# A change to a kernel

A Trainium2 kernel in Tile for eight cores. Each change is traced through the code before it is run; then its result is given, and at the end why.

## The reference

~~~python
import numpy as np
import jax
import jax.numpy as jnp
def _softmax(x, axis=-1):
    return jax.nn.softmax(x, axis=axis)
def _gelu(x):
    return jax.nn.gelu(x, approximate=True)
def _silu(x):
    return jax.nn.silu(x)
def _sigmoid(x):
    return jax.nn.sigmoid(x)
def _layernorm(x, axis=-1, eps=1e-05):
    m = jnp.mean(x, axis=axis, keepdims=True)
    v = jnp.var(x, axis=axis, keepdims=True)
    return (x - m) / jnp.sqrt(v + eps)
def _scatter_add(tgt, idx, src, axis=0):
    return tgt.at[idx].add(src)
def _segment_sum(src, seg, n):
    return jax.ops.segment_sum(src, seg, n)
kernel_name = 'mk_adj_resnorm_d2_adj_r2_0d8848'
def setup_float32(seed: int=0):
    np.random.seed(seed)
    _w = jnp.asarray
    def _rec_inputs():
        import jax
        import jax.numpy as jnp
        _gk = jax.random.key(0)
        x = -0.0005207 + 1.001 * jax.random.normal(jax.random.fold_in(_gk, 1), (4096, 128), jnp.float32)
        _a = jax.random.bernoulli(jax.random.fold_in(_gk, 2), 0.00195312, (4096, 4096))
        _a = jnp.logical_or(_a, jnp.swapaxes(_a, -1, -2))
        _a = jnp.logical_or(_a, jnp.eye(4096, dtype=bool))
        _af = _a.astype(jnp.float32)
        _af = _af * jax.random.uniform(jax.random.fold_in(_gk, 3), (4096, 4096), jnp.float32, 0.05, 5.41998)
        adj = _af
        return (x, adj)
    x, adj = _rec_inputs()
    def _L0_gnn_setup():
        import jax, jax.numpy as jnp
        import numpy as np
        N = 4096
        C = 128
        key = jax.random.key(0)
        k1, k2, k3 = jax.random.split(key, 3)
        x = jax.random.normal(k1, (N, C), dtype=jnp.float32)
        evals = jax.random.uniform(k2, (N,), dtype=jnp.float32)
        evecs = jax.random.normal(k3, (N, N), dtype=jnp.float32)
        t = jnp.ones((1,), dtype=jnp.float32)
        return {'x': x, 'evals': evals, 'evecs': evecs, 't': t}
    _L0_gnn_all = _L0_gnn_setup()
    _L0_gnn_in = {k: v for k, v in _L0_gnn_all.items() if k in ('evals', 't')}
    del _L0_gnn_all
    def _L1_gnn_setup():
        import jax, jax.numpy as jnp
        import numpy as np
        N = 4096
        F_IN = 128
        F_OUT = 128
        key = jax.random.key(0)
        k1, k2, k3, k4 = jax.random.split(key, 4)
        x = jax.random.normal(k1, (N, F_IN), dtype=jnp.float32)
        adj = jax.random.uniform(k2, (N, N), dtype=jnp.float32)
        bound = 1.0 / np.sqrt(F_IN)
        W = jax.random.uniform(k3, (F_OUT, F_IN), minval=-bound, maxval=bound, dtype=jnp.float32)
        b = jax.random.uniform(k4, (F_OUT,), minval=-bound, maxval=bound, dtype=jnp.float32)
        return {'x': x, 'adj': adj, 'W': W, 'b': b}
    _L1_gnn_all = _L1_gnn_setup()
    _L1_gnn_in = {k: v for k, v in _L1_gnn_all.items() if k in ('W', 'b')}
    del _L1_gnn_all
    return {'x': x, 'adj': adj, 'L0_gnn_evals': _L0_gnn_in['evals'], 'L0_gnn_t': _L0_gnn_in['t'], 'L1_gnn_W': _L1_gnn_in['W'], 'L1_gnn_b': _L1_gnn_in['b']}
def reference_float32(x, adj, L0_gnn_evals, L0_gnn_t, L1_gnn_W, L1_gnn_b):
    import jax
    import jax.numpy as jnp
    def _L0_gnn_ref(x, evals, evecs, t):
        import jax, jax.numpy as jnp
        import numpy as np
        N = 4096
        C = 128
        t_eff = jnp.clip(t[0], 1e-08, None)
        x_spec = jnp.einsum('nk,nc->kc', evecs, x)
        coefs = jnp.exp(-evals * t_eff)[:, None]
        out = jnp.einsum('nk,kc->nc', evecs, coefs * x_spec)
        return out
    def _L1_gnn_ref(x, adj, W, b):
        import jax, jax.numpy as jnp
        import numpy as np
        N = 4096
        F_IN = 128
        F_OUT = 128
        rowsum = adj.sum(axis=1)
        d_inv_sqrt = jnp.power(rowsum, -0.5)
        d_inv_sqrt = jnp.where(jnp.isinf(d_inv_sqrt), 0.0, d_inv_sqrt)
        adj_norm = d_inv_sqrt[:, None] * adj * d_inv_sqrt[None, :]
        h = adj_norm @ x
        return h @ W.T + b
    x = _layernorm(x + _L0_gnn_ref(x, L0_gnn_evals, adj, L0_gnn_t), axis=-1)
    x = _layernorm(x + _L1_gnn_ref(x, adj, L1_gnn_W, L1_gnn_b), axis=-1)
    return x
_drawn_inputs = setup_float32
def setup_float32(seed=0):
    import zlib
    import numpy as np
    out = dict(_drawn_inputs(seed))
    spreads = {}
    factors = {}
    for name, (base, spread) in spreads.items():
        noise = np.random.default_rng([zlib.crc32(name.encode()), seed]).standard_normal(out[name].shape)
        drawn = base * np.exp(spread * noise) if base else spread * noise
        out[name] = jnp.asarray(drawn.astype(out[name].dtype))
    for name, factor in factors.items():
        out[name] = (out[name] * factor).astype(out[name].dtype)
    return out
def setup_inputs():
    return {k: jnp.asarray(v).astype(jnp.bfloat16) for k, v in setup_float32(0).items()}
def reference(**inputs):
    out = reference_float32(**{k: v.astype(jnp.float32) for k, v in inputs.items()})
    return jax.tree.map(lambda v: v.astype(jnp.bfloat16), out)
~~~

## The kernel

This version passes the check below.

~~~python
import concourse.bass as bass
import concourse.tile as tile
from concourse import mybir
from concourse.replica_groups import get_cc_xor_peer_info
F32 = mybir.dt.float32
BF16 = mybir.dt.bfloat16
ACTF = mybir.ActivationFunctionType
ALU = mybir.AluOpType
AX = mybir.AxisListType
EIGHT = ("core_a", "core_b", "hbm")
GROUPS = [list(range(8))]
def input_shard_spec():
    return {
        "adj": (None, EIGHT),
        "L0_gnn_evals": (EIGHT,),
    }
def kernel(tc, ins, outs):
    nc = tc.nc
    adj, x = ins["adj"], ins["x"]
    evals, t_in, W, b = ins["L0_gnn_evals"], ins["L0_gnn_t"], ins["L1_gnn_W"], ins["L1_gnn_b"]
    out = outs[0]
    pid = nc.sync.partition_id()
    with (
        tc.tile_pool(name="const", bufs=1) as const,
        tc.tile_pool(name="big", bufs=1) as big,
        tc.tile_pool(name="small", bufs=4) as small,
        tc.tile_pool(name="psum", bufs=1, space=bass.MemoryType.PSUM) as ps,
    ):
        A = [big.tile([128, 4, 512], BF16, name=f"A{r}") for r in range(8)]
        AT = [big.tile([128, 2, 4, 128], F32, name=f"AT{r}") for r in range(8)]
        X = [big.tile([128, 2, 4, 128], BF16, name=f"X{i}") for i in range(4)]
        send1 = [big.tile([128, 8, 130], BF16, name=f"send1_{q}") for q in range(4)]
        recv1 = [big.tile([128, 9, 130], BF16, name=f"recv1_{q}") for q in range(4)]
        PIECES = [(0, 0, 128), (1, 0, 128), (2, 0, 128), (3, 0, 64), (3, 64, 128)]
        GATHER_SEM = [9, 9, 10, 11]
        BANK_DESTS = [4, 4, 4, 8, 4]
        send2 = [big.tile([128, 8, hi - lo], BF16, name=f"send2_{i}") for i, (q, lo, hi) in enumerate(PIECES)]
        recv2 = [big.tile([128, 8, 128], BF16, name=f"recv2_{q}") for q in range(4)]
        fin = [big.tile([128, 128], BF16, name=f"fin{q}") for q in range(4)]
        every = [big.tile([128, 8, 2, 128], BF16, name=f"every{g}") for g in range(2)]
        ident = const.tile([128, 128], F32, name="ident")
        identb = const.tile([128, 128], BF16, name="identb")
        warm = const.tile([128, 512], BF16, name="warm")
        ev = const.tile([128, 4], BF16, name="ev")
        tt = const.tile([128, 1], BF16, name="tt")
        bb = const.tile([128, 128], BF16, name="bb")
        Wt = const.tile([128, 128], BF16, name="Wt")
        WT = const.tile([128, 128], BF16, name="WT")
        nt = const.tile([128, 1], F32, name="nt")
        coef = const.tile([128, 4], F32, name="coef")
        sq = const.tile([128, 1], F32, name="sq")
        epsb = const.tile([128, 1], F32, name="epsb")
        z = const.tile([128, 4, 130], BF16, name="z")
        sc = [const.tile([128, 4], F32, name=f"sc{q}") for q in range(4)]
        dx = [const.tile([128, 128], BF16, name=f"dx{q}") for q in range(4)]
        xs = [const.tile([128, 128], BF16, name=f"xs{q}") for q in range(4)]
        def load_x(r):
            nc.sync.dma_start(
                out=X[r // 2][:, r % 2].rearrange("p (g e) c -> p g (e c)", g=2),
                in_=x[512 * r : 512 * r + 512, :].rearrange("(g p e) c -> p g (e c)", g=2, p=128),
            )
        def load_a(r, g0, g1):
            nc.sync.dma_start(
                out=A[r][:, 2 * g0 : 2 * g1].rearrange("p (g e) k -> p g (e k)", e=2),
                in_=adj[512 * r + 256 * g0 : 512 * r + 256 * g1, :].rearrange("(g p e) k -> p g (e k)", p=128, e=2),
            )
        def ATb(r):
            return AT[r][:].rearrange("k g q p -> k (g q p)").bitcast(BF16).rearrange("k (g q p e) -> k g q p e", g=2, q=4, e=2)
        def bank(tag, bufs, name):
            return ps.tile([128, 512], F32, name=name, tag=tag, bufs=bufs)
        with tc.manual_schedule():
            for r in range(8):
                load_a(r, 0, 1)
                load_x(r)
                if r < 7:
                    load_a(r, 1, 2)
                else:
                    for e in range(2):
                        nc.sync.dma_start(
                            out=A[7][:, 2 + e, :], in_=adj[3840:4096, :].rearrange("(p e) k -> e p k", e=2)[e]
                        )
                if r == 1:
                    nc.sync.dma_start(out=ev[:].rearrange("p (g e) -> p g e", g=2), in_=evals[:].rearrange("(g p e) -> p g e", g=2, p=128))
                    nc.sync.dma_start(out=tt[:], in_=t_in[:].unsqueeze(0).to_broadcast([128, 1]))
            nc.sync.dma_start(out=Wt[:], in_=W[:, :])
            for q in range(4):
                nc.sync.dma_start(
                    out=recv1[q][:, 8, 0:128],
                    in_=x[bass.ds(pid * 512 + 256 * (q // 2), 256), :].rearrange("(p e) c -> e p c", e=2)[q % 2],
                )
            nc.sync.dma_start(out=bb[:], in_=b[:].unsqueeze(0).to_broadcast([128, 128]))
            nc.vector.memset(warm[:], 0.0)
            nc.gpsimd.memset(ident[:], 0.0)
            nc.gpsimd.affine_select(
                out=ident[:], in_=ident[:], compare_op=ALU.not_equal, fill=1.0, base=0,
                pattern=[[-1, 128]], channel_multiplier=1,
            )
            nc.vector.memset(epsb[:], 1e-5)
            nc.vector.memset(z[:, :, 128:130], 1.0)
            for q in range(4):
                nc.gpsimd.memset(send1[q][:, :, 128:130], 0.0)
                nc.gpsimd.memset(recv1[q][:, 8, 128:130], 0.0)
            nc.vector.tensor_copy(out=identb[:], in_=ident[:])
            wm = bank("a", 3, "wm")
            for i in range(5):
                nc.tensor.matmul(wm[:], lhsT=warm[:, 0:128], rhs=warm[:], start=True, stop=True)
            y = [bank("y", 2, f"y{g}") for g in range(2)]
            def transposes(r, h):
                tp = bank("a", 3, "tp")
                for j in range(4):
                    g, q = j // 2, 2 * h + j % 2
                    nc.tensor.transpose(
                        tp[:, 128 * j : 128 * j + 128], A[r][:].bitcast(F32)[:, q, 128 * g : 128 * g + 128], ident[:]
                    )
                nc.vector.tensor_copy(
                    out=AT[r][:, :, 2 * h : 2 * h + 2, :], in_=tp[:].rearrange("k (g q p) -> k g q p", g=2, q=2)
                )
            def s1(r, h):
                for q in (2 * h, 2 * h + 1):
                    for kq in range(4):
                        g, e = kq // 2, kq % 2
                        nc.tensor.matmul(
                            y[g][:, 128 * e : 128 * e + 128],
                            lhsT=A[r][:, q, 256 * g + e : 256 * g + 256 : 2],
                            rhs=X[r // 2][:, r % 2, q, :],
                            start=(r == 0 and q == 0 and e == 0),
                            stop=(r == 7 and q == 3),
                            skip_group_check=True,
                        )
            for r in range(7):
                for h in range(2):
                    transposes(r, h)
                    s1(r, h)
                if r == 3:
                    nc.vector.tensor_scalar(out=nt[:], in0=tt[:], scalar1=1e-8, scalar2=-1.0, op0=ALU.max, op1=ALU.mult)
                    nc.scalar.activation(out=coef[:], in_=ev[:], func=ACTF.Exp, scale=nt[:, 0:1])
                    nc.scalar.activation(out=sq[:], in_=epsb[:], func=ACTF.Sqrt)
            s1(7, 0)
            s1(7, 1)
            nc.vector.tensor_tensor(
                out=z[:, 0:2, 0:128], in0=y[0][:, 0:256].rearrange("p (e c) -> p e c", e=2),
                in1=coef[:, 0:2].unsqueeze(2).to_broadcast([128, 2, 128]), op=ALU.mult,
            )
            for e in range(2):
                nc.scalar.activation(
                    out=z[:, 2 + e, 0:128], in_=y[1][:, 128 * e : 128 * e + 128], func=ACTF.Copy, scale=coef[:, 2 + e : 3 + e]
                )
            transposes(7, 0)
            transposes(7, 1)
            def s2(q, i):
                r0, r1 = ((0, 3), (3, 6), (6, 8))[i]
                o = bank("o", 3, "o")
                for r in range(r0, r1):
                    for kq in range(4):
                        nc.tensor.matmul(
                            o[:, 129 * (r - r0) : 129 * (r - r0) + 129],
                            lhsT=ATb(r)[:, kq // 2, q, :, kq % 2], rhs=z[:, kq, 0:129],
                            start=(kq == 0), stop=(kq == 3),
                        )
                nc.scalar.copy(
                    out=send1[q][:, r0:r1, 0:129], in_=o[:, 0 : 129 * (r1 - r0)].rearrange("p (r c) -> p r c", c=129)
                )
            def exchange1(q):
                inc = cc.remote_dma_broadcast_einops(recv1[q][:, 0:8, :], send1[q][:], remote_sem=cc.sems[q], rearrange="R p S f -> S p R f")
                cc.wait_inc(cc.sems[q], inc, acquire=[recv1[q][:, 0:8, :]])
            L, N = {}, {}
            def ln1_sum(q, lo=0, hi=129):
                if q != 1:
                    red = L[q][0] if q in L else const.tile([128, 129], F32, name=f"red{q}")
                    nc.vector.tensor_reduce(
                        out=red[:, lo:hi], in_=recv1[q][:, :, lo:hi].rearrange("p s c -> p c s"), axis=AX.X, op=ALU.add
                    )
                else:
                    red = bank("y", 2, "redp")
                    for s in range(9):
                        nc.tensor.matmul(red[:, 0:129], lhsT=identb[:], rhs=recv1[q][:, s, 0:129], start=(s == 0), stop=(s == 8))
                L[q] = (red,) if lo else (red[:, 0:128], red[:, 128:129])
            def ln1_bn(q):
                u, rsum = L[q]
                st = small.tile([128, 6], F32, name="st")
                nc.vector.bn_stats(out=st[:], in_=u)
                L[q] = (u, rsum, st)
            def ln1_nz(q, eng):
                rsum = L[q][0][:, 128:129] if len(L[q]) == 1 else L[q][1]
                nz = const.tile([128, 1], F32, name=f"nz{q}")
                eng.tensor_scalar(out=nz[:], in0=rsum, scalar1=0.0, scalar2=1e30, op0=ALU.is_equal, op1=ALU.mult)
                eng.tensor_tensor(out=nz[:], in0=nz[:], in1=rsum, op=ALU.add)
                N[q] = nz
            def ln1_stats(q):
                u, rsum, st = L[q]
                nz = N[q]
                mv = const.tile([128, 2], F32, name=f"mv{q}")
                nc.vector.bn_aggr(out=mv[:], in_=st[:])
                sr = const.tile([128, 2], F32, name=f"sr{q}")
                nc.vector.tensor_single_scalar(out=sr[:, 0:1], in_=mv[:, 1:2], scalar=1e-5, op=ALU.add)
                nc.vector.tensor_scalar(out=sr[:, 1:2], in0=mv[:, 1:2], scalar1=1e-5, scalar2=nz[:, 0:1], op0=ALU.add, op1=ALU.mult)
                L[q] = (u, nz, mv, sr)
            def ln1_sqrt(q):
                u, nz, mv, sr = L[q]
                sd = const.tile([128, 2], F32, name=f"sd{q}")
                nc.scalar.activation(out=sd[:], in_=sr[:], func=ACTF.Sqrt)
                L[q] = (u, mv, sd)
            def ln1_rc(q):
                u, mv, sd = L[q]
                rc = const.tile([128, 2], F32, name=f"rc{q}")
                nc.vector.reciprocal(out=rc[:], in_=sd[:])
                L[q] = (u, mv, sd, rc)
            def ln1_dx(q):
                u, mv, sd, rc = L[q]
                nc.vector.tensor_scalar(out=dx[q][:], in0=u, scalar1=mv[:, 0:1], scalar2=rc[:, 1:2], op0=ALU.subtract, op1=ALU.mult)
            def ln1_dx_scalar(q):
                u, mv, sd, rc = L[q]
                nm = const.tile([128, 1], F32, name=f"nm{q}")
                nc.vector.tensor_scalar(out=nm[:], in0=mv[:, 0:1], scalar1=rc[:, 1:2], scalar2=-1.0, op0=ALU.mult, op1=ALU.mult)
                nc.scalar.activation(out=dx[q][:], in_=u, func=ACTF.Identity, scale=rc[:, 1:2], bias=nm[:, 0:1])
            def ln1_scales(q):
                u, mv, sd, rc = L[q]
                t = sc[q]
                nc.gpsimd.tensor_scalar(out=t[:, 0:1], in0=sd[:, 1:2], scalar1=rc[:, 0:1], scalar2=None, op0=ALU.mult)
                nc.gpsimd.tensor_scalar(out=t[:, 1:2], in0=t[:, 0:1], scalar1=rc[:, 0:1], scalar2=None, op0=ALU.mult)
                nc.gpsimd.tensor_scalar(out=t[:, 2:3], in0=mv[:, 0:1], scalar1=t[:, 1:2], scalar2=-1.0, op0=ALU.mult, op1=ALU.mult)
                nc.gpsimd.tensor_scalar(out=t[:, 3:4], in0=t[:, 0:1], scalar1=t[:, 0:1], scalar2=1e-5, op0=ALU.mult, op1=ALU.mult)
            def ln1_xs(q):
                u = L[q][0]
                nc.scalar.activation(out=xs[q][:], in_=u, func=ACTF.Identity, scale=sc[q][:, 1:2], bias=sc[q][:, 2:3])
            def ln1_bs(q):
                nc.vector.scalar_tensor_tensor(out=xs[q][:], in0=bb[:], scalar=sc[q][:, 0:1], in1=xs[q][:], op0=ALU.mult, op1=ALU.add)
            ob = {}
            def s3(i, h, kqs):
                q, lo, hi = PIECES[i]
                m = hi - lo
                n = BANK_DESTS[i]
                o = ob[i, h]
                for kq in kqs:
                    for r in range(n * h, n * h + n):
                        nc.tensor.matmul(
                            o[:, m * (r - n * h) : m * (r - n * h) + m], lhsT=dx[kq][:],
                            rhs=ATb(r)[:, kq // 2, q, lo:hi, kq % 2],
                            start=(kq == 0 and r == n * h), stop=(kq == 3), skip_group_check=True,
                        )
            def s3_out(i, h, eng):
                q, lo, hi = PIECES[i]
                n = BANK_DESTS[i]
                dst = send2[i][:, n * h : n * h + n, :].rearrange("p r c -> p (r c)")
                src = ob[i, h][:, 0 : n * (hi - lo)]
                if eng is nc.scalar:
                    nc.scalar.copy(out=dst, in_=src)
                else:
                    nc.vector.tensor_copy(out=dst, in_=src)
            def exchange2(i):
                q, lo, hi = PIECES[i]
                dst = recv2[q][:, :, lo:hi]
                inc = cc.remote_dma_broadcast_einops(dst, send2[i][:], remote_sem=cc.sems[4 + i], rearrange="R p S f -> S p R f")
                cc.wait_inc(cc.sems[4 + i], inc, acquire=[dst])
            F = {}
            def fin_mm(q):
                f = bank(*(("a", 3, "f"), ("y", 2, "f"), ("o", 3, "f"), ("o", 3, "f"))[q])
                nc.tensor.matmul(f[:, 0:128], lhsT=identb[:], rhs=xs[q][:], start=True, stop=False)
                for s in range(8):
                    nc.tensor.matmul(f[:, 0:128], lhsT=recv2[q][:, s, :], rhs=WT[:], start=False, stop=(s == 7))
                mv = const.tile([128, 2], F32, name=f"mv2_{q}")
                sr = const.tile([128, 2], F32, name=f"sr2_{q}")
                st = const.tile([128, 6], F32, name=f"st2_{q}")
                F[q] = (f, st, mv, sr)
            def fin_bn(q):
                f, st, mv, sr = F[q]
                nc.vector.bn_stats(out=st[:], in_=f[:, 0:128])
            def fin_ag(q):
                f, st, mv, sr = F[q]
                nc.vector.bn_aggr(out=mv[:], in_=st[:])
                nc.scalar.activation(out=sr[:, 0:1], in_=mv[:, 1:2], func=ACTF.Sqrt, bias=sc[q][:, 3:4])
            def fin_rc(q):
                f, st, mv, sr = F[q]
                nc.vector.reciprocal(out=sr[:, 0:1], in_=sr[:, 0:1])
            def fin_nm(q):
                f, st, mv, sr = F[q]
                if q % 2 == 0:
                    nc.vector.tensor_scalar(out=sr[:, 1:2], in0=mv[:, 0:1], scalar1=sr[:, 0:1], scalar2=-1.0, op0=ALU.mult, op1=ALU.mult)
                    nc.scalar.activation(out=fin[q][:], in_=f[:, 0:128], func=ACTF.Identity, scale=sr[:, 0:1], bias=sr[:, 1:2])
                else:
                    nc.vector.tensor_scalar(
                        out=fin[q][:], in0=f[:, 0:128], scalar1=mv[:, 0:1], scalar2=sr[:, 0:1], op0=ALU.subtract, op1=ALU.mult
                    )
            def gather(q, arm, rank):
                peer = get_cc_xor_peer_info(arm.logical, rank, node_id_4=arm.node_id_4)
                cc.remote_dma(
                    every[q // 2][:, rank, q % 2, :], fin[q][:], remote_sem=cc.sems[GATHER_SEM[q]],
                    pid=peer.peer_pid, routing_id=peer.peer_routing_id, dma_engine_mask=peer.peer_dma_mask,
                )
            def arrivals(sem, arm):
                total, bufs = 0, []
                for q in range(4):
                    if GATHER_SEM[q] != sem:
                        continue
                    bufs.append(every[q // 2][:, :, q % 2, :])
                    for r in range(8):
                        peer = get_cc_xor_peer_info(arm.logical + r, r, node_id_4=arm.node_id_4)
                        total += bin(peer.peer_dma_mask).count("1")
                cc.wait_inc(cc.sems[sem], total, acquire=bufs)
            def store(g, lo, hi):
                nc.sync.dma_start(
                    out=out.rearrange("(r g p e) c -> g p r (e c)", r=8, g=2, p=128)[g, lo:hi],
                    in_=every[g][lo:hi].rearrange("p r e c -> p r (e c)"),
                )
            with tc.collective(
                replica_groups=GROUPS,
                shared_outs=[t[:] for t in recv1 + recv2 + every],
                sems=12,
            ) as cc:
                for i in range(3):
                    s2(0, i)
                exchange1(0)
                wp = bank("a", 3, "wp")
                wpb = wp[:].bitcast(BF16)[:, 0:128]
                nc.tensor.transpose(wpb, Wt[:], identb[:])
                nc.vector.tensor_copy(out=WT[:], in_=wpb)
                for i in range(3):
                    s2(1, i)
                exchange1(1)
                ln1_sum(0)
                ln1_bn(0)
                ln1_nz(0, nc.vector)
                ln1_stats(0)
                s2(2, 0)
                s2(2, 1)
                ln1_sqrt(0)
                s2(2, 2)
                exchange1(2)
                ln1_rc(0)
                ln1_dx(0)
                ln1_scales(0)
                s2(3, 0)
                ln1_sum(1)
                s2(3, 1)
                ln1_bn(1)
                ln1_nz(1, nc.vector)
                ln1_stats(1)
                ln1_sqrt(1)
                s2(3, 2)
                exchange1(3)
                ln1_sum(2, 64, 129)
                ln1_nz(2, nc.gpsimd)
                ln1_rc(1)
                ln1_dx_scalar(1)
                ln1_sum(2, 0, 64)
                ln1_scales(1)
                ln1_bn(2)
                ln1_stats(2)
                ln1_sqrt(2)
                ln1_sum(3, 64, 129)
                ln1_nz(3, nc.gpsimd)
                ln1_rc(2)
                ln1_dx_scalar(2)
                ln1_sum(3, 0, 64)
                ln1_scales(2)
                ln1_xs(0)
                ln1_xs(1)
                ln1_bn(3)
                ln1_stats(3)
                for k, tag in (((0, 0), "a"), ((0, 1), "a"), ((1, 0), "a"), ((1, 1), "y"), ((2, 0), "o"), ((2, 1), "o"), ((3, 0), "o")):
                    ob[k] = bank(tag, 2 if tag == "y" else 3, "s3" + tag)
                slots = list(ob)
                for kq in range(3):
                    for k in slots:
                        s3(*k, [kq])
                ln1_sqrt(3)
                ln1_rc(3)
                ln1_dx(3)
                ln1_bs(0)
                ln1_scales(3)
                ln1_xs(2)
                def finish_slot(i):
                    for h in range(2):
                        s3(i, h, [3])
                        s3_out(i, h, nc.vector if h == 0 else nc.scalar)
                    exchange2(i)
                finish_slot(0)
                finish_slot(1)
                s3(3, 0, [3])
                s3_out(3, 0, nc.scalar)
                exchange2(3)
                finish_slot(2)
                ln1_bs(1)
                ob[4, 0] = bank("a", 3, "s3a")
                ob[4, 1] = bank("a", 3, "s3a")
                s3(4, 0, range(4))
                s3_out(4, 0, nc.scalar)
                ln1_xs(3)
                s3(4, 1, range(4))
                s3_out(4, 1, nc.vector)
                exchange2(4)
                ln1_bs(2)
                ln1_bs(3)
                for q in range(4):
                    fin_mm(q)
                fin_bn(0)
                fin_ag(0)
                fin_bn(1)
                fin_rc(0)
                fin_ag(1)
                fin_nm(0)
                fin_rc(1)
                fin_nm(1)
                fin_bn(2)
                fin_ag(2)
                fin_bn(3)
                fin_rc(2)
                fin_ag(3)
                fin_nm(2)
                fin_rc(3)
                fin_nm(3)
                for arm in tc.SwitchCoreId([mybir.EngineType.Pool, mybir.EngineType.SP], n=128):
                    rank = arm.logical % 8
                    for q in range(4):
                        gather(q, arm, rank)
                    if rank == 0:
                        arrivals(9, arm)
                        store(0, 0, 64)
                        store(0, 64, 128)
                        arrivals(10, arm)
                        arrivals(11, arm)
                        store(1, 0, 64)
                        store(1, 64, 128)
~~~

## The check

Each version is built for the chip and then run in the instruction-level simulator with its race detector on. The run must end, and the outputs must be finite and agree with the reference within bounds. A version can fail by a data race, a semaphore race, a deadlock, NaN or inf, wrong values, a read of memory that it has not written, or a refusal by the build. The simulator fills memory that was never written with NaN and refuses most reads of bytes that still belong to an earlier tile. Tile gives a tile its slot at its first write; tiles of one tag take their slots in the order in which the code first writes them, while other ready work may be reordered; a deadlock over slots is found when the kernel is built.

## Change 1, to the kernel above

~~~diff
--- before.py
+++ after.py
@@ -219,6 +219,8 @@
                 nc.gpsimd.tensor_scalar(out=t[:, 0:1], in0=sd[:, 1:2], scalar1=rc[:, 0:1], scalar2=None, op0=ALU.mult)
                 nc.gpsimd.tensor_scalar(out=t[:, 1:2], in0=t[:, 0:1], scalar1=rc[:, 0:1], scalar2=None, op0=ALU.mult)
                 nc.gpsimd.tensor_scalar(out=t[:, 2:3], in0=mv[:, 0:1], scalar1=t[:, 1:2], scalar2=-1.0, op0=ALU.mult, op1=ALU.mult)
+            def ln1_eps(q):
+                t = sc[q]
                 nc.gpsimd.tensor_scalar(out=t[:, 3:4], in0=t[:, 0:1], scalar1=t[:, 0:1], scalar2=1e-5, op0=ALU.mult, op1=ALU.mult)
             def ln1_xs(q):
                 u = L[q][0]
@@ -254,10 +256,13 @@
                 cc.wait_inc(cc.sems[4 + i], inc, acquire=[dst])
             F = {}
             def fin_mm(q):
-                f = bank(*(("a", 3, "f"), ("y", 2, "f"), ("o", 3, "f"), ("o", 3, "f"))[q])
-                nc.tensor.matmul(f[:, 0:128], lhsT=identb[:], rhs=xs[q][:], start=True, stop=False)
+                f = bank(*(("a", 3, "f"), ("a", 3, "f"), ("y", 2, "f"), ("o", 3, "f"))[q])
+                if q < 3:
+                    nc.tensor.matmul(f[:, 0:128], lhsT=identb[:], rhs=xs[q][:], start=True, stop=False)
                 for s in range(8):
-                    nc.tensor.matmul(f[:, 0:128], lhsT=recv2[q][:, s, :], rhs=WT[:], start=False, stop=(s == 7))
+                    nc.tensor.matmul(f[:, 0:128], lhsT=recv2[q][:, s, :], rhs=WT[:], start=(q == 3 and s == 0), stop=(q < 3 and s == 7))
+                if q == 3:
+                    nc.tensor.matmul(f[:, 0:128], lhsT=identb[:], rhs=xs[q][:], start=False, stop=True)
                 mv = const.tile([128, 2], F32, name=f"mv2_{q}")
                 sr = const.tile([128, 2], F32, name=f"sr2_{q}")
                 st = const.tile([128, 6], F32, name=f"st2_{q}")
@@ -329,6 +334,7 @@
                 ln1_rc(0)
                 ln1_dx(0)
                 ln1_scales(0)
+                ln1_eps(0)
                 s2(3, 0)
                 ln1_sum(1)
                 s2(3, 1)
@@ -344,15 +350,17 @@
                 ln1_dx_scalar(1)
                 ln1_sum(2, 0, 64)
                 ln1_scales(1)
+                ln1_eps(1)
                 ln1_bn(2)
                 ln1_stats(2)
                 ln1_sqrt(2)
                 ln1_sum(3, 64, 129)
                 ln1_nz(3, nc.gpsimd)
                 ln1_rc(2)
-                ln1_dx_scalar(2)
+                ln1_dx(2)
                 ln1_sum(3, 0, 64)
                 ln1_scales(2)
+                ln1_eps(2)
                 ln1_xs(0)
                 ln1_xs(1)
                 ln1_bn(3)
@@ -363,6 +371,8 @@
                 for kq in range(3):
                     for k in slots:
                         s3(*k, [kq])
+                ob[4, 0] = bank("y", 2, "s3y")
+                s3(4, 0, range(3))
                 ln1_sqrt(3)
                 ln1_rc(3)
                 ln1_dx(3)
@@ -374,38 +384,37 @@
                         s3(i, h, [3])
                         s3_out(i, h, nc.vector if h == 0 else nc.scalar)
                     exchange2(i)
-                finish_slot(0)
-                finish_slot(1)
                 s3(3, 0, [3])
                 s3_out(3, 0, nc.scalar)
                 exchange2(3)
-                finish_slot(2)
+                ln1_eps(3)
+                for i in range(3):
+                    finish_slot(i)
+                s3(4, 0, [3])
+                s3_out(4, 0, nc.vector)
+                ob[4, 1] = bank("a", 3, "s3a")
+                s3(4, 1, range(4))
+                s3_out(4, 1, nc.scalar)
+                exchange2(4)
                 ln1_bs(1)
-                ob[4, 0] = bank("a", 3, "s3a")
-                ob[4, 1] = bank("a", 3, "s3a")
-                s3(4, 0, range(4))
-                s3_out(4, 0, nc.scalar)
                 ln1_xs(3)
-                s3(4, 1, range(4))
-                s3_out(4, 1, nc.vector)
-                exchange2(4)
                 ln1_bs(2)
-                ln1_bs(3)
                 for q in range(4):
                     fin_mm(q)
                 fin_bn(0)
+                ln1_bs(3)
                 fin_ag(0)
                 fin_bn(1)
+                fin_ag(1)
                 fin_rc(0)
-                fin_ag(1)
                 fin_nm(0)
                 fin_rc(1)
+                fin_bn(2)
                 fin_nm(1)
-                fin_bn(2)
                 fin_ag(2)
                 fin_bn(3)
+                fin_ag(3)
                 fin_rc(2)
-                fin_ag(3)
                 fin_nm(2)
                 fin_rc(3)
                 fin_nm(3)
~~~

### Trace

1. The diff, hunk by hunk.
 - `ln1_scales` loses its fourth instruction. A new `ln1_eps(q)` writes `sc[q][:, 3:4]` on gpsimd.
 - `fin_mm`: tags become a, a, y, o (before: a, y, o, o). For q=3 the `identb` by `xs[3]` matmul moves from first to last, with new start/stop flags.
 - `ln1_eps(0)`, `(1)`, `(2)` calls are added. `ln1_dx_scalar(2)` becomes `ln1_dx(2)`, which writes `dx[2]`.
 - `ob[4, 0]` is now a third-generation tile of tag y, with `s3(4, 0, range(3))` run early.
 - Piece 3 is finished and exchanged first (`sems[7]`), then `ln1_eps(3)`, then pieces 0 to 2, then piece 4 with `ob[4, 1]` in tag a. The copy engines of piece 4 swap.
 - `ln1_bs(1)`, `ln1_xs(3)` and `ln1_bs(2)` follow piece 4. `ln1_bs(3)` moves from before the `fin_mm` loop to after `fin_bn(0)`.
 - The `fin_*` statistics calls are reordered.

2. `ln1_eps`: is `t[:, 0:1]` written before it is read, and column 3 before its reader? `ln1_scales(q)` writes `t[:, 0:1]` on gpsimd, and every `ln1_eps(q)` call follows its `ln1_scales(q)`. For q=3, `ln1_scales(3)` precedes `ln1_xs(2)`, and `ln1_eps(3)` follows `exchange2(3)`. The reader is `bias=sc[q][:, 3:4]` in `fin_ag(q)`, much later. Operands are SBUF `[128, 1]` fp32, with no PSUM for gpsimd. Both ends use partitions 0 to 127, so each core reads its own partitions. This closes.

3. `ln1_dx(2)`: it unpacks `u, mv, sd, rc = L[2]`. `ln1_rc(2)` just before sets exactly that tuple. `u` is `red2[:, 0:128]` in SBUF, completed by `ln1_sum(2, 0, 64)`, which set the pair form. `mv[:, 0:1]` and `rc[:, 1:2]` are fp32 scalars of one dtype. The formula (u − mean)·rc equals the scalar form. The `nm2` tile vanishes with its only reader.

4. Tag y, two slots. First writes in order: y0, y1, redp, `ob[1, 1]`, `ob[4, 0]`, f(2). y0 and y1 are last read by the two `z` computations before `s2`. `ob[4, 0]` needs redp or `ob[1, 1]` free. redp is read by `ln1_bn(1)`, `ln1_nz(1)`, `ln1_dx_scalar(1)` and `ln1_xs(1)`, all coded before the `ob` loop, and none waits on `s3`. So the slot comes free. f(2) needs `ob[1, 1]` (read out in `finish_slot(1)`) or `ob[4, 0]` (read out by `s3_out(4, 0, nc.vector)`). Both are before the `fin_mm` loop.

5. Tag a, three slots: `ob[0, 0]`, `ob[0, 1]`, `ob[1, 0]`, `ob[4, 1]`, f(0), f(1). `ob[4, 1]` is first written after the `finish_slot` loop has copied out the first three. f(0) and f(1) take two slots already drained. Tag o: `ob[2, 0]`, `ob[2, 1]`, `ob[3, 0]`, f(3). All three are copied out before f(3). No slot cycle appears; 3+2+3 is still eight banks.

6. Accumulation in `ob[4, 0]`: m=64, n=4, so 256 columns. Trip kq=0, r=0 has start=True and clears the bank's bits. r=1 to 3 find clear bits and overwrite. kq=1 and 2 add. Later `s3(4, 0, [3])` has start=False and stop=True and adds. No other tile lives in that bank in between. `ob[4, 1]` runs r=4 to 7 with start at `r == n * h` = 4. Correct.

7. Accumulation in `fin_mm`. For q<3: `identb` matmul start=True, then s=0 to 7 with start=False, stop at s=7. For q=3: s=0 start=True, s=1 to 7 add, then the `identb` matmul start=False, stop=True. All cover columns 0:128. By the Trainium skill's PSUM page the first must clear and the rest add; that holds in both branches.

8. Exchanges. `exchange2(3)` uses `sems[7]` and `recv2[3][:, :, 0:64]`; `exchange2(4)` uses `sems[8]` and columns 64:128. Each semaphore is still used once, with the same increment and wait. Every core runs the same order 3, 0, 1, 2, 4, so even a blocking wait meets peers that have sent. `send2[3]` is written by one scalar copy of 512 columns before the send; `send2[4]` gets destinations 0 to 3 from vector and 4 to 7 from scalar before `exchange2(4)`. This closes.

9. Does each `fin_mm(q)` read a complete `xs[q]`?
 - q=0: `ln1_xs(0)`, `ln1_bs(0)`, both before the loop.
 - q=1: `ln1_xs(1)`, then `ln1_bs(1)` after `exchange2(4)`, before the loop.
 - q=2: `ln1_xs(2)`, then `ln1_bs(2)`, before the loop.
 - q=3: `ln1_xs(3)` is before the loop, but `ln1_bs(3)` is coded after `fin_bn(0)`, behind `for q in range(4): fin_mm(q)`.
 The matmul `lhsT=identb[:], rhs=xs[q][:], start=False, stop=True` of q=3 is therefore traced before the write in `ln1_bs(3)`.

10. Can moving that matmul to the end of its group make it see the later write? Dependencies come from tile access history in traced order. The read at q=3 depends on the last earlier writer, `ln1_xs(3)`. `ln1_bs(3)` then becomes a write after that read, so it must wait for the matmul. Being late on the PE queue changes when the read runs, not which value it gets. Ordered this way it is neither a race nor a read of unwritten bytes. Vector waits for `fin_mm(3)`, which needs `recv2[3]`, `WT` and `xs[3]` and no later vector work, so it is no deadlock.

11. What is lost? `ln1_bs(q)` forms `xs = bb * sc[:, 0:1] + xs`, with `sc[:, 0:1]` = sqrt(rowsum). That is the only place where `b` enters. `fin_mm(3)` sums LN(x)·sqrt(rowsum) and the scaled `h @ W.T`, without b·sqrt(rowsum). Nothing reads `xs[3]` after `ln1_bs(3)`.

12. How large is it? `b` is uniform within 1/sqrt(128) = 0.088, rms about 0.051. The first layer norm has rms near 1 and the `h @ W.T` part is small beside it, so the final layer norm scales by about 1. A quarter of the output rows (q=3 on every core) miss about 0.05 rms per element, up to about 0.09. The relative error is near 5% in those rows and about 2.5% over the whole output. bf16 rounding is about 0.4%. The bounds are not printed, so detection is likely rather than certain.

13. The `fin` reordering. `fin_rc(0)` still follows `fin_ag(0)`; `fin_nm(0)` follows `fin_rc(0)`; `fin_rc(1)` follows `fin_ag(1)`; q=2 and 3 keep bn, ag, rc, nm. Each q has its own `st`, `mv`, `sr`. The gathers remain after all four `fin_nm`. This closes.

14. Weighing. Slots, accumulation groups, semaphores and the new `ln1_eps` all hold. One fault stands on every schedule: `fin_mm(3)` consumes `xs[3]` before the bias is added. The result stays finite and properly synchronised, and it lacks `b` in a quarter of the rows. The forecast is wrong values, with the doubt resting on the unprinted tolerance.

Verdict before the run: it gives wrong values (chance of passing: 15 in 100).

### Result

The version gave wrong values.

~~~text
AssertionError: relative error 2.496082e-02 > 2e-2
assert 0.02496081951791361 < 0.02
~~~

## Trying a fix

Steps 9 to 12 found this fault: `fin_mm(3)` reads `xs[3]` before `ln1_bs(3)` adds `b`. The message's relative error, 0.02496 against the bound 0.02, is step 12's estimate of about 2.5%. The repair must trace that write before the q=3 matmul.

~~~diff
--- before.py
+++ after.py
@@ -400,8 +400,9 @@
                 ln1_xs(3)
                 ln1_bs(2)
-                for q in range(4):
+                for q in range(3):
                     fin_mm(q)
                 fin_bn(0)
                 ln1_bs(3)
+                fin_mm(3)
                 fin_ag(0)
                 fin_bn(1)
~~~

`ln1_bs(3)` now precedes the only reader of `xs[3]`, so the matmul waits for the biased value. Vector still runs `fin_bn(0)` first, and the `identb` matmul stays last in its group. `fin_bn(0)` needs only `fin_mm(0)`, so no cycle arises; `F[3]` is set before `fin_bn(3)`. The tile of tag o still follows its drained predecessors. The remaining risk is a second fault that the wrong values hid, which the trace makes unlikely. Chance of passing: 93 in 100.

The patched version passed the check.

The pass confirms that the missing bias in row group 3 was the only fault the check could see; the patched version was not run on a chip. The patch cures it and keeps every other line of the change, `ln1_bs(3)` behind `fin_bn(0)` included. It gives up tracing `fin_mm(3)` ahead of that update. Placing `ln1_bs(3)` before the original loop would mend it too, at the cost of its new place behind `fin_bn(0)`.

## Why change 1 failed

Tile orders accesses to a tile as the code traces them: a read depends on the writes coded before it, and a write coded after it waits for it. The rule comes from Tile's access history. Before the change, all four `ln1_bs` calls stood ahead of the `fin_mm` loop, and that placement alone protected these lines. A chip would be harmed as well, since the program itself, properly synchronised, omits the bias.

The trace in hindsight. Steps 9 to 11 decided the case and hold. Step 12 left the unprinted bound open and called detection likely; the failing run settled that doubt. Steps 4 to 8, on slots, accumulation groups and exchanges, agree with the pass of the patched version, which keeps those parts of the change. No second fault showed.

To carry over. When a change moves an in-place update of a tile past calls that read it, check each reader's place in the traced code: under Tile an earlier-coded read gets the old value, however late its matmul stands in its accumulation group.
